# Embedding lookup, inner-product layer and MLP over 39 categorical fields

A Trainium2 kernel in raw Bass, and a series of changes to it. Each change is traced through the code, then its result is given.

The kernel scores 2048 rows in eight steps of 256. Fourteen small-table fields are looked up by one-hot matmuls against tables split into three bf16 parts, and the other 25 fields are gathered by indirect DMAs on the GPSIMD queue. The tensor engine transposes `x`, projects it with `wjh` and `wjl`, and runs the MLP; the scalar engine casts, squares and applies Relu; the vector engine builds one-hots, fills `x` and sums. Tables are staged through four `stage` slots that share memory with `x[2]` and `x[3]`, and the small-table ids pass through the single buffer `idb` into `idh`. Every order across engines comes from hand-written semaphore counts, and a static timetable fixes the instruction order of the steps inside the tensor, scalar and vector engines.

## The inputs

The reference program's inputs, by name, type and shape:

~~~text
dense_ctx: float32 [2048, 16]
ids: int32 [2048, 39]
tbl_0: float32 [125000, 64]
tbl_1: float32 [1250, 64]
tbl_2: float32 [1000, 64]
tbl_3: float32 [1000, 64]
tbl_4: float32 [1000, 64]
tbl_5: float32 [1000, 64]
tbl_6: float32 [1250, 64]
tbl_7: float32 [1250, 64]
tbl_8: float32 [1250, 64]
tbl_9: float32 [1000, 64]
tbl_10: float32 [1000, 64]
tbl_11: float32 [1250, 64]
tbl_12: float32 [1000, 64]
tbl_13: float32 [125000, 64]
tbl_14: float32 [12500, 64]
tbl_15: float32 [1250, 64]
tbl_16: float32 [1250, 64]
tbl_17: float32 [12500, 64]
tbl_18: float32 [125000, 64]
tbl_19: float32 [1000, 64]
tbl_20: float32 [1250, 64]
tbl_21: float32 [1000, 64]
tbl_22: float32 [12500, 64]
tbl_23: float32 [12500, 64]
tbl_24: float32 [1250, 64]
tbl_25: float32 [1250, 64]
tbl_26: float32 [1000, 64]
tbl_27: float32 [1250, 64]
tbl_28: float32 [1250, 64]
tbl_29: float32 [1250, 64]
tbl_30: float32 [1250, 64]
tbl_31: float32 [1250, 64]
tbl_32: float32 [12500, 64]
tbl_33: float32 [1250, 64]
tbl_34: float32 [1000, 64]
tbl_35: float32 [1250, 64]
tbl_36: float32 [1000, 64]
tbl_37: float32 [12500, 64]
tbl_38: float32 [12500, 64]
W_top1: float32 [144, 512]
b_top1: float32 [512]
W_top2: float32 [512, 256]
b_top2: float32 [256]
W_top3: float32 [256, 1]
L0_rec_inner_w: float32 [128, 39]
~~~

## The kernel

This version passes the check below.

~~~python
from contextlib import ExitStack
import concourse.bass as bass
import numpy as np
from concourse import mybir
F32 = mybir.dt.float32
BF16 = mybir.dt.bfloat16
F16 = mybir.dt.float16
F32R = mybir.dt.float32r
I32 = mybir.dt.int32
ALU = mybir.AluOpType
ACT = mybir.ActivationFunctionType
AX = mybir.AxisListType
P = 128
B, F, E, U = 2048, 39, 64, 128
D, H1, H2 = 16, 512, 256
TB = 128
NB = 2 * TB
STEPS = B // NB
KP = 125
PAIR_CH = [8] * 6 + [10]
PAIRS = len(PAIR_CH)
N_ONEHOT = 2 * PAIRS
MAX_CH = max(PAIR_CH)
PARTS = 3
J = 3
EG = 22
PITCH = J * EG
KT = J * F
UNITS = EG // 2
ORDER = [(g // 2, g % 2, j) for g in range(EG) for j in range(J) if g + EG * j < E]
QUADS = len(ORDER) // 4
FIRST_OF_UNIT = [min(n for n, o in enumerate(ORDER) if o[0] == u) for u in range(UNITS)] + [E]
XR = 4
SQ = 3
OHR = 3
STAGES = 4
HALVES = (slice(0, 4), slice(4, N_ONEHOT))
JOBS = [
    ("look", (0, 0), -0.9), ("look", (0, 1), -0.8), ("mlp", 0, 3), ("look", (1, 0), 3.5),
    ("look", (1, 1), 4.5), ("mlp", 1, 6.5), ("look", (2, 0), 7), ("look", (2, 1), 7),
    ("mlp", 2, 9.5), ("look", (3, 0), 10), ("look", (3, 1), 10.5), ("mlp", 3, 11.5),
    ("look", (4, 0), 12), ("look", (4, 1), 12.5), ("look", (5, 0), 13.5), ("look", (5, 1), 13.5),
    ("look", (6, 0), 15.5), ("look", (6, 1), 17),
]
assert len(JOBS) % 2 == 0
START = -4
TURN_AT = [-1.2, -1.2] + [2 * u - 4.3 for u in range(2, UNITS)]
TURN_LAG = 0.2
HIGH_LAG = -0.1
LOW_LAG = 0.5
QUAD_AT = [2 * ORDER[4 * q + 3][0] + ORDER[4 * q + 3][1] for q in range(QUADS)]
SQUARE_LAG = 0.1
ADD_LAG = 0.6
JOB_LAG = 0.4
FILL_LAG = 0.6
READ_LAG = -0.2
HOT_LEAD = 2.7
HOT_AT = [at - HOT_LEAD for kind, what, at in JOBS if kind == "look" and what[1] == 0]
CAST_AT = max(HOT_AT) + 1
def mlp_jobs(s):
    for n, (kind, part, at) in enumerate(JOBS):
        if kind == "mlp":
            yield n, max(at, EG - 0.6) if part >= 2 and isinstance(s, int) and s == STEPS - 1 else at
def last_in_ring(n, ring, slot):
    return max(m for m in range(n) if m % ring == slot)
def timetable(rows, s):
    steps = [(at + k * EG, k, name, n) for k in (-1, 0, 1) for at, name, n in rows(s + k)
             if START <= at + k * EG < START + EG]
    return [step[1:] for step in sorted(steps, key=lambda step: step[0])]
LOOKS = 2 * PAIRS
MLP_READS = [2, 4, 6, 7]
MLPS = MLP_READS[-1]
def build(nc, tables, ids, ids_by_field, dense_t, w_t, w1, b1, w2, b2, w3, out):
    with ExitStack() as ctx:
        def sb(name, shape, dt):
            return ctx.enter_context(nc.sbuf_tensor(name, shape, dt))
        def pb(name, shape, dt):
            return ctx.enter_context(nc.psum_tensor(name, shape, dt))
        def sem(name):
            return ctx.enter_context(nc.semaphore(name))
        x_all = sb("x_all", [P, 4, F * PITCH], F32)
        x = [x_all[:, k, :] for k in range(4)]
        x_slots = [t.rearrange("p (f c) -> p f c", c=PITCH) for t in x]
        stage = [x_all[0:KP, 2:4, :].rearrange("p k c -> p (k c)")[:, k * 2 * MAX_CH * E:][:, 0:2 * ch * E]
                 .rearrange("p (q c e) -> p q c e", q=2, c=ch)
                 for k, ch in [(n % STAGES, ch) for n, ch in enumerate(PAIR_CH)]]
        idx = [sb(f"idx{k}", [P, F], I32) for k in range(4)]
        idb = sb("idb", [KP, N_ONEHOT, NB], I32)
        idh = sb("idh", [KP, N_ONEHOT, NB], F16)
        onehot = [sb(f"onehot{k}", [KP, MAX_CH, 2, NB], BF16) for k in range(OHR)]
        table = [sb(f"table{k}", [KP, 2, ch, PARTS, E], BF16) for k, ch in enumerate(PAIR_CH)]
        row_no = {ch: sb(f"row_no{ch}", [KP, ch], F32) for ch in sorted(set(PAIR_CH))}
        xh = sb("xh", [KT, XR, 2, NB], F32R)
        xl = sb("xl", [KT, XR, 2, NB], F32R)
        wj = [sb(f"wj{j}", [KT, U], F32) for j in range(J)]
        wjh = [sb(f"wjh{j}", [KT, U], F32R) for j in range(J)]
        wjl = [sb(f"wjl{j}", [KT, U], F32R) for j in range(J)]
        ident = sb("ident", [P, P], F32)
        ones = sb("ones", [P, P], F32)
        sq = [sb(f"sq{k}", [P, 4 * NB], F32) for k in range(SQ)]
        acc_all = sb("acc_all", [P, 2, 4 * NB], F32)
        acc = [acc_all[:, k, :] for k in range(2)]
        z = [sb(f"z{k}", [P, NB], F32) for k in range(2)]
        dense = sb("dense", [P, B], F32R)
        dense_f = acc_all[0:D, :, :].rearrange("p k c -> p (k c)")
        y = [sb(f"y{k}", [1, NB], F32) for k in range(2)]
        w1z = sb("w1z", [P, H1], F32)
        w1d = sb("w1d", [P, H1], F32R)
        w2s = sb("w2s", [P, H1 // P, H2], F32)
        w3s = sb("w3s", [P, H2 // P], F32)
        b1s = sb("b1s", [P, H1 // P], F32)
        b2s = sb("b2s", [P, H2 // P], F32)
        h1 = sb("h1", [P, H1 // P, NB], F32)
        w1d_f = h1[0:D, 0:2, :].rearrange("p k c -> p (k c)")
        h2 = sb("h2", [P, H2 // P, NB], F32)
        delta = [pb(f"delta{k}", [P, 4 * NB], F32) for k in range(2)]
        turned = [pb(f"turned{k}", [P, 2, 2, TB], F32) for k in range(2)]
        side = [pb(f"side{k}", [P, 512], F32) for k in range(2)]
        idx_in = [sem(f"idx_in{k}") for k in range(4)]
        gathered = [sem(f"gathered{k}") for k in range(4)]
        idb_in = [sem(f"idb_in{half}") for half in range(2)]
        tables_in = [sem(f"tables_in{k}") for k in range(PAIRS)]
        wj_in = sem("wj_in")
        mlp_in = sem("mlp_in")
        rest_in = sem("rest_in")
        stored = [sem(f"stored{k}") for k in range(2)]
        pads_zero = sem("pads_zero")
        ones_set = sem("ones_set")
        wj_zero = sem("wj_zero")
        dense_zero = sem("dense_zero")
        ident_set = sem("ident_set")
        rows_set = sem("rows_set")
        part1 = sem("part1")
        rest1 = sem("rest1")
        part2 = sem("part2")
        split = sem("split")
        cast = sem("cast")
        hot = sem("hot")
        looked = sem("looked")
        filled = sem("filled")
        turned_up = sem("turned_up")
        xh_ready = sem("xh_ready")
        xl_ready = sem("xl_ready")
        dense_high = sem("dense_high")
        dense_low = sem("dense_low")
        wj_high = sem("wj_high")
        wj_low = sem("wj_low")
        projected = sem("projected")
        squared = sem("squared")
        summed = sem("summed")
        z_ready = sem("z_ready")
        mlp_done = sem("mlp_done")
        mlp_read = sem("mlp_read")
        out_row = out.rearrange("b o -> o b")
        at_units = lambda s: s * UNITS
        at_quads = lambda s: s * QUADS
        at_sums = lambda s: s * (QUADS - 1)
        at_looks = lambda s: (s + 1) * LOOKS
        at_pairs = lambda s: (s + 1) * PAIRS
        at_mlps = lambda s: (s - 1) * 4
        at_reads = lambda s: (s - 1) * MLPS
        def in_range(s, first=0, last=STEPS - 1):
            return not isinstance(s, int) or first <= s <= last
        def wait(eng, semaphore, value):
            if not isinstance(value, int) or value > 0:
                eng.wait_ge(semaphore, value)
        def supersteps(eng, step, first, last):
            assert (last - first) % 2 == 1
            with eng.Fori(0, (last - first + 1) // 2) as i:
                for k in range(2):
                    step(i * 2 + (first + k), (first + k) % 2)
        with nc.Block() as block:
            @block.sync
            def _(sp):
                def load_idx(s, k):
                    sp.dma_start(idx[k][:, :], ids[bass.ds((s * 2 + k % 2) * TB, TB), :]).then_inc(idx_in[k], 16)
                def load_idb(s):
                    for half, fields in enumerate(HALVES):
                        src = ids_by_field[fields, bass.ds(s * NB, NB)]
                        sp.dma_start(idb[:, fields, :], src.partition_broadcast(KP)).then_inc(idb_in[half], 16)
                load_idx(0, 0)
                load_idx(0, 1)
                load_idb(0)
                for k, ch in enumerate(PAIR_CH):
                    if k >= STAGES:
                        sp.wait_ge(split, k - STAGES + 1)
                    for q in range(2):
                        sp.dma_start(stage[k][:, q, :, :], tables[2 * k + q].rearrange("(p c) e -> p c e", c=ch)).then_inc(tables_in[k], 16)
                    if k == STAGES - 1:
                        sp.dma_start(dense_f[:, :], dense_t).then_inc(mlp_in, 16)
                        sp.dma_start(w1d_f[:, :], w1[P:P + D, :]).then_inc(mlp_in, 16)
                        sp.wait_ge(wj_zero, J)
                        for j in range(J):
                            sp.dma_start(wj[j][j:KT:J, :], w_t).then_inc(wj_in, 16)
                load_idx(1, 2)
                load_idx(1, 3)
                sp.wait_ge(cast, 2)
                load_idb(1)
                sp.dma_start(w1z[:, :], w1[0:P, :]).then_inc(rest_in, 16)
                sp.dma_start(w2s[:, :, :], w2.rearrange("(k p) n -> p k n", p=P)).then_inc(rest_in, 16)
                with nc.allow_non_contiguous_dma(reason="small vectors, once"):
                    sp.dma_start(w3s[:, :], w3.rearrange("(k p) o -> p (k o)", p=P)).then_inc(rest_in, 16)
                    sp.dma_start(b1s[:, :], b1.rearrange("(k p) -> p k", p=P)).then_inc(stored[0], 16)
                    sp.dma_start(b2s[:, :], b2.rearrange("(k p) -> p k", p=P)).then_inc(stored[1], 16)
                def step(s, p):
                    for k in (2 * p, 2 * p + 1):
                        sp.wait_ge(gathered[k], (s - p) * (8 * (F - N_ONEHOT)))
                        load_idx(s, k)
                    sp.wait_ge(cast, s * 2)
                    load_idb(s)
                supersteps(sp, step, 2, STEPS - 1)
                sp.wait_ge(cast, STEPS * 2)
                load_idb(STEPS - 1)
                for k in range(2):
                    sp.wait_ge(stored[k], 16 + 16 * (STEPS // 2))
            @block.gpsimd
            def _(pool):
                def gather(s, p, first=False):
                    if not first:
                        pool.wait_ge(turned_up, at_units(s - 1))
                    for k in (2 * p, 2 * p + 1):
                        pool.wait_ge(idx_in[k], 16 if first else s * 8 + (16 - 8 * p))
                        if not first:
                            pool.nop(nofuse=True)
                        for f in range(N_ONEHOT, F):
                            pool.indirect_dma_start(
                                x_slots[k][:, f, 0:E], None, tables[f],
                                bass.IndirectOffsetOnAxis(idx[k][:, f:f + 1], 0),
                            ).then_inc(gathered[k], 16)
                for ch, rows in row_no.items():
                    pool.iota(rows[:, :], [[1, ch]], base=0, channel_multiplier=ch,
                              allow_small_or_imprecise_dtypes=True).then_inc(rows_set, 1)
                pool.wait_ge(ones_set, 1)
                pool.affine_select(ident[:, :], ones[:, :], [[-1, P]], ALU.is_equal, 0.0,
                                   base=0, channel_multiplier=1).then_inc(ident_set, 1)
                gather(0, 0, first=True)
                pool.wait_ge(split, PAIRS)
                gather(1, 1, first=True)
                supersteps(pool, gather, 2, STEPS - 1)
            @block.tensor
            def _(pe):
                def free_bank(s, n):
                    known = isinstance(s, int)
                    for back in range(3):
                        for m in reversed(range(n if back == 0 else len(JOBS))):
                            kind, what = JOBS[m][:2]
                            there = not known or (s - back >= 1 if kind == "mlp" else -1 <= s - back < STEPS - 1)
                            if m % 2 == n % 2 and there:
                                if kind == "look":
                                    pe.wait_ge(filled, at_looks(s - back) + 2 * what[0] + what[1] + 1)
                                else:
                                    pe.wait_ge(mlp_read, at_reads(s - back) + MLP_READS[what])
                                return
                def look_up(s, n, k, h):
                    free_bank(s, n)
                    if h == 0:
                        pe.wait_ge(hot, at_pairs(s) + k + 1)
                    if isinstance(s, int) and s == -1 and h == 0:
                        pe.wait_ge(split, k + 1)
                    for q in range(2):
                        for c in range(PAIR_CH[k]):
                            mm = pe.matmul(side[n % 2][:, q * PARTS * E:(q + 1) * PARTS * E],
                                           onehot[k % OHR][:, c, q, h * TB:(h + 1) * TB],
                                           table[k][:, q, c, :, :].rearrange("p r e -> p (r e)"),
                                           start=c == 0, stop=c == PAIR_CH[k] - 1)
                    mm.then_inc(looked, 1)
                def mlp(s, n, part, p):
                    if part == 0:
                        pe.wait_ge(z_ready, s)
                    free_bank(s, n)
                    bank = side[n % 2]
                    if part < 2:
                        for m in range(2):
                            cols = slice((2 * part + m) * P, (2 * part + m + 1) * P)
                            o = bank[:, m * NB:(m + 1) * NB]
                            pe.matmul(o, w1z[:, cols], z[1 - p][:, :], start=True, stop=False)
                            mm = pe.matmul(o, w1d[:, cols], dense[:, bass.ds((s - 1) * NB, NB)],
                                           start=False, stop=True)
                    elif part == 2:
                        for m in range(2):
                            for k in range(H1 // P):
                                if m == 0:
                                    pe.wait_ge(mlp_read, at_reads(s) + k + 1)
                                mm = pe.matmul(bank[:, m * NB:(m + 1) * NB], w2s[:, k, m * P:(m + 1) * P],
                                               h1[:, k, :], start=k == 0, stop=k == H1 // P - 1)
                    else:
                        for k in range(H2 // P):
                            pe.wait_ge(mlp_read, at_reads(s) + MLP_READS[1] + k + 1)
                            mm = pe.matmul(bank[0:1, 0:NB], w3s[:, k:k + 1], h2[:, k, :],
                                           start=k == 0, stop=k == H2 // P - 1)
                    mm.then_inc(mlp_done, 1)
                def transpose(s, u, p):
                    if u == 0:
                        for k in (2 * p, 2 * p + 1):
                            pe.wait_ge(gathered[k], (s - p + 2) * (8 * (F - N_ONEHOT)))
                        pe.wait_ge(filled, at_looks(s))
                    wait(pe, xl_ready, at_units(s) + (u - 1 if u >= 2 else 0))
                    for g in range(2):
                        for h in range(2):
                            e0 = 2 * u + g
                            mm = pe.transpose(turned[u % 2][0:KT, g, h, :], x[2 * p + h][:, e0:e0 + EG * (KT - 1) + 1:EG],
                                              ident[:, :])
                    mm.then_inc(turned_up, 1)
                def project(s, group):
                    u, g = group // 2, group % 2
                    if g == 0:
                        pe.wait_ge(xl_ready, at_units(s) + u + 1)
                    for n in range(len(ORDER)):
                        if ORDER[n][:2] != (u, g):
                            continue
                        j = ORDER[n][2]
                        quad = n // 4
                        if n % 4 == 0:
                            wait(pe, squared, at_quads(s) + quad - 1)
                        o = delta[quad % 2][:, (n % 4) * NB:(n % 4 + 1) * NB]
                        pe.matmul(o, wjh[j][:, :], xh[:, u % XR, g, :], start=True, stop=False)
                        pe.matmul(o, wjh[j][:, :], xl[:, u % XR, g, :], start=False, stop=False)
                        mm = pe.matmul(o, wjl[j][:, :], xh[:, u % XR, g, :], start=False, stop=True)
                        if n % 4 == 3:
                            mm.then_inc(projected, 1)
                def rows(s):
                    todo = []
                    if in_range(s):
                        todo += [(TURN_AT[u] + TURN_LAG, "transpose", u) for u in range(UNITS)]
                        todo += [(g, "project", g) for g in range(EG)]
                    if in_range(s, last=STEPS - 2):
                        todo += [(at + JOB_LAG, "look up", n) for n, (kind, _, at) in enumerate(JOBS) if kind == "look"]
                    if in_range(s, first=1, last=STEPS):
                        todo += [(at + JOB_LAG, "mlp", n) for n, at in mlp_jobs(s)]
                    return todo
                def step(s, p):
                    for k, name, n in timetable(rows, s):
                        if name == "transpose":
                            transpose(s + k, n, (p + k) % 2)
                        elif name == "project":
                            project(s + k, n)
                        elif name == "look up":
                            look_up(s + k, n, *JOBS[n][1])
                        else:
                            mlp(s + k, n, JOBS[n][1], (p + k) % 2)
                pe.wait_ge(ident_set, 1)
                for n, (kind, what, _) in enumerate(JOBS):
                    if kind == "look":
                        look_up(-1, n, *what)
                pe.wait_ge(pads_zero, 2)
                pe.wait_ge(wj_low, J)
                step(-1, 1)
                step(0, 0)
                pe.wait_ge(pads_zero, 4)
                pe.wait_ge(dense_low, 4)
                pe.wait_ge(rest_in, 16 * 3)
                supersteps(pe, step, 1, STEPS - 2)
                step(STEPS - 1, 1)
                step(STEPS, 0)
            @block.scalar
            def _(act):
                def cast_ids(s, half):
                    fields = HALVES[half]
                    act.wait_ge(idb_in[half], s * 16 + 16)
                    if half == 0:
                        wait(act, hot, at_pairs(s - 1))
                    act.activation(idh[:, fields, :], idb[:, fields, :], ACT.Copy).then_inc(cast, 1)
                def free_xr(s, u):
                    last = u - XR if u >= XR else last_in_ring(UNITS, XR, u % XR)
                    wait(act, projected, at_quads(s if u >= XR else s - 1) + (FIRST_OF_UNIT[last + 1] - 1) // 4 + 1)
                def high_half(s, u):
                    act.wait_ge(turned_up, at_units(s) + u + 1)
                    free_xr(s, u)
                    act.activation(xh[:, u % XR, :, :], turned[u % 2][0:KT, :, :, :].rearrange("p g h b -> p g (h b)"),
                                   ACT.Copy).then_inc(xh_ready, 1)
                def square(s, quad, p):
                    act.wait_ge(projected, at_quads(s) + quad + 1)
                    if quad == 0:
                        to = acc[p]
                    else:
                        wait(act, summed, at_sums(s) + quad - 1 - (SQ - 1))
                        to = sq[(quad - 1) % SQ]
                    act.activation(to[:, :], delta[quad % 2][:, :], ACT.Square).then_inc(squared, 1)
                def read_mlp(s, n, part, p):
                    act.wait_ge(mlp_done, at_mlps(s) + part + 1)
                    bank = side[n % 2]
                    if part < 3:
                        to, bias = ((h1, b1s), (h1, b1s), (h2, b2s))[part]
                        for m in range(2):
                            k = 2 * part + m if part < 2 else m
                            act.activation(to[:, k, :], bank[:, m * NB:(m + 1) * NB], ACT.Relu,
                                           bias=bias[:, k:k + 1]).then_inc(mlp_read, 1)
                    else:
                        act.wait_ge(stored[1 - p], s * 8 + 8 * p)
                        act.activation(y[1 - p][:, :], bank[0:1, 0:NB], ACT.Copy).then_inc(mlp_read, 1)
                        act.wait_ge(mlp_read, at_reads(s) + MLPS)
                        act.dma_start(out_row[:, bass.ds((s - 1) * NB, NB)], y[1 - p][:, :]).then_inc(stored[1 - p], 16)
                def rows(s):
                    todo = []
                    if in_range(s):
                        todo += [(TURN_AT[u] + HIGH_LAG, "high half", u) for u in range(UNITS)]
                        todo += [(QUAD_AT[q] + SQUARE_LAG, "square", q) for q in range(QUADS)]
                    if in_range(s, first=1, last=STEPS):
                        todo += [(at + JOB_LAG + READ_LAG, "read mlp", n) for n, at in mlp_jobs(s)]
                    if in_range(s, last=STEPS - 2):
                        todo += [(CAST_AT + 0.1 * half, "cast ids", half) for half in range(2)]
                    return todo
                def step(s, p):
                    for k, name, n in timetable(rows, s):
                        if name == "high half":
                            high_half(s + k, n)
                        elif name == "square":
                            square(s + k, n, (p + k) % 2)
                        elif name == "read mlp":
                            read_mlp(s + k, n, JOBS[n][1], (p + k) % 2)
                        else:
                            cast_ids(s + k + 2, n)
                cast_ids(0, 0)
                cast_ids(0, 1)
                for k in range(PAIRS + 1):
                    if k < PAIRS:
                        act.wait_ge(tables_in[k], 32)
                        act.activation(table[k][:, :, :, 0, :], stage[k], ACT.Copy).then_inc(part1, 1)
                    if k:
                        act.wait_ge(rest1, k)
                        act.activation(table[k - 1][:, :, :, 1, :], stage[k - 1], ACT.Copy).then_inc(part2, 1)
                    if k == STAGES - 1:
                        act.wait_ge(wj_in, 16 * J)
                        for j in range(J):
                            act.activation(wjh[j][:, :], wj[j][:, :], ACT.Copy).then_inc(wj_high, 1)
                        act.wait_ge(mlp_in, 32)
                        act.wait_ge(dense_zero, 2)
                        act.activation(dense[0:D, :], dense_f[:, :], ACT.Copy).then_inc(dense_high, 1)
                        act.activation(dense[64:64 + D, :], dense_f[:, :], ACT.Copy).then_inc(dense_high, 1)
                        act.activation(w1d[0:D, :], w1d_f[:, :], ACT.Copy).then_inc(dense_high, 1)
                        act.activation(w1d[32:32 + D, :], w1d_f[:, :], ACT.Copy).then_inc(dense_high, 1)
                act.wait_ge(dense_low, 2)
                act.activation(dense[96:96 + D, :], dense[32:32 + D, :].bitcast(F32), ACT.Copy).then_inc(dense_low, 1)
                act.activation(w1d[96:96 + D, :], w1d[64:64 + D, :].bitcast(F32), ACT.Copy).then_inc(dense_low, 1)
                cast_ids(1, 0)
                cast_ids(1, 1)
                step(-1, 1)
                step(0, 0)
                for k in range(2):
                    act.wait_ge(stored[k], 16)
                supersteps(act, step, 1, STEPS - 2)
                step(STEPS - 1, 1)
                step(STEPS, 0)
            @block.vector
            def _(dve):
                def make_hot(s, k):
                    dve.wait_ge(cast, (s + 1) * 2 + (1 if 2 * k + 2 <= HALVES[0].stop else 2))
                    if k >= OHR:
                        dve.wait_ge(looked, at_looks(s) + 2 * (k - OHR) + 2)
                    elif not (isinstance(s, int) and s == -1):
                        dve.wait_ge(looked, at_looks(s - 1) + 2 * last_in_ring(PAIRS, OHR, k) + 2)
                    ch = PAIR_CH[k]
                    for c in range(ch):
                        ins = dve.tensor_scalar(onehot[k % OHR][:, c, :, :], idh[:, 2 * k:2 * k + 2, :],
                                                row_no[ch][:, c:c + 1], None, ALU.is_equal)
                    ins.then_inc(hot, 1)
                def low_half(s, u):
                    dve.wait_ge(xh_ready, at_units(s) + u + 1)
                    dve.tensor_tensor(xl[:, u % XR, :, :], turned[u % 2][0:KT, :, :, :].rearrange("p g h b -> p g (h b)"),
                                      xh[:, u % XR, :, :].bitcast(F32), ALU.subtract).then_inc(xl_ready, 1)
                def fill(s, n, k, h, p):
                    dve.wait_ge(looked, at_looks(s) + 2 * k + h + 1)
                    parts = side[n % 2][:, 0:2 * PARTS * E].rearrange("p (q r e) -> p q e r", q=2, r=PARTS)
                    dve.tensor_reduce(x_slots[2 * p + h][:, 2 * k:2 * k + 2, 0:E], parts, AX.X, ALU.add).then_inc(filled, 1)
                def add(s, quad, p):
                    if quad == 0:
                        return
                    dve.wait_ge(squared, at_quads(s) + quad + 1)
                    if quad > 1:
                        dve.wait_ge(summed, at_sums(s) + quad - 1)
                    dve.tensor_tensor(acc[p][:, :], acc[p][:, :], sq[(quad - 1) % SQ][:, :], ALU.add).then_inc(summed, 1)
                    if quad == QUADS - 1:
                        dve.wait_ge(summed, at_sums(s) + quad)
                        dve.tensor_reduce(z[p][:, :], acc[p][:, :].rearrange("p (e b) -> p b e", e=4), AX.X,
                                          ALU.add).then_inc(z_ready, 1)
                def rows(s):
                    todo = []
                    if in_range(s):
                        todo += [(TURN_AT[u] + LOW_LAG, "low half", u) for u in range(UNITS)]
                        todo += [(QUAD_AT[q] + ADD_LAG, "add", q) for q in range(QUADS)]
                    if in_range(s, last=STEPS - 2):
                        todo += [(at + FILL_LAG, "fill", n) for n, (kind, _, at) in enumerate(JOBS) if kind == "look"]
                        todo += [(HOT_AT[k], "make hot", k) for k in range(PAIRS)]
                    return todo
                def step(s, p):
                    for k, name, n in timetable(rows, s):
                        if name == "low half":
                            low_half(s + k, n)
                        elif name == "add":
                            add(s + k, n, (p + k) % 2)
                        elif name == "fill":
                            fill(s + k, n, *JOBS[n][1], (p + k + 1) % 2)
                        else:
                            make_hot(s + k, n)
                dve.memset(ones[:, :], 1.0).then_inc(ones_set, 1)
                for j in range(J):
                    dve.memset(wj[j][:, :], 0.0).then_inc(wj_zero, 1)
                for t in x_slots[0:2]:
                    dve.memset(t[:, :, E:PITCH], 0.0).then_inc(pads_zero, 1)
                dve.memset(w1d[:, :].bitcast(F32), 0.0).then_inc(dense_zero, 1)
                dve.memset(dense[:, :].bitcast(F32), 0.0).then_inc(dense_zero, 1)
                dve.wait_ge(rows_set, len(row_no))
                make_hot(-1, 0)
                make_hot(-1, 1)
                def fill_first(pair):
                    for n, (kind, what, _) in enumerate(JOBS):
                        if kind == "look" and what[0] == pair:
                            fill(-1, n, *what, 0)
                for k in range(PAIRS + 1):
                    if k < PAIRS:
                        dve.wait_ge(part1, k + 1)
                        dve.tensor_tensor(stage[k], stage[k], table[k][:, :, :, 0, :], ALU.subtract).then_inc(rest1, 1)
                    if k:
                        dve.wait_ge(part2, k)
                        dve.tensor_tensor(table[k - 1][:, :, :, 2, :], stage[k - 1], table[k - 1][:, :, :, 1, :],
                                          ALU.subtract).then_inc(split, 1)
                    if k == PAIRS - 2:
                        dve.wait_ge(wj_high, J)
                        for j in range(J):
                            dve.tensor_tensor(wjl[j][:, :], wj[j][:, :], wjh[j][:, :].bitcast(F32), ALU.subtract).then_inc(wj_low, 1)
                        dve.wait_ge(dense_high, 4)
                        dve.tensor_tensor(dense[32:32 + D, :], dense_f[:, :], dense[0:D, :].bitcast(F32), ALU.subtract).then_inc(dense_low, 1)
                        dve.tensor_tensor(w1d[64:64 + D, :], w1d_f[:, :], w1d[0:D, :].bitcast(F32), ALU.subtract).then_inc(dense_low, 1)
                    if k >= 2:
                        fill_first(k - 2)
                        if k < PAIRS:
                            make_hot(-1, k)
                fill_first(PAIRS - 1)
                dve.wait_ge(split, PAIRS)
                for t in x_slots[2:4]:
                    dve.memset(t[:, :, E:PITCH], 0.0).then_inc(pads_zero, 1)
                step(-1, 1)
                step(0, 0)
                supersteps(dve, step, 1, STEPS - 2)
                step(STEPS - 1, 1)
                step(STEPS, 0)
def kernel(**inputs):
    import concourse.bacc as bacc
    from concourse.bass_utils import run_bass_kernel_spmd as run
    nc = bacc.Bacc("TRN2", target_bir_lowering=False, num_devices=1)
    arrays = {}
    def put(name, a):
        a = np.ascontiguousarray(a)
        arrays[name] = a
        return nc.dram_tensor(name, a.shape, mybir.dt.from_np(a.dtype), kind="ExternalInput").ap()
    small = []
    for ch in PAIR_CH:
        small += [f for f in range(F) if inputs[f"tbl_{f}"].shape[0] == KP * ch and f not in small][:2]
    slots = small + [f for f in range(F) if f not in small]
    ids = np.asarray(inputs["ids"])
    tables = [put(f"tbl_{f}", inputs[f"tbl_{f}"]) for f in slots]
    args = [
        put("ids", ids[:, slots]),
        put("ids_by_field", ids[:, small].T),
        put("dense_t", np.asarray(inputs["dense_ctx"]).T),
        put("w_t", np.asarray(inputs["L0_rec_inner_w"])[:, slots].T),
    ]
    args += [put(n, inputs[n]) for n in ("W_top1", "b_top1", "W_top2", "b_top2", "W_top3")]
    out = nc.dram_tensor("out", (B, 1), F32, kind="ExternalOutput").ap()
    build(nc, tables, *args, out)
    r = run(nc, [arrays], core_ids=[0])
    return r.results[0]["out"]
~~~

## The check

Each version is built for the chip and then run in the instruction-level simulator with its race detector on. The run must end, and the outputs must be finite and agree with the reference within bounds. A version can fail by a data race (a PSUM bank conflict among them), a semaphore race, a deadlock, NaN or inf, wrong values, a read of memory that it has not written, or a refusal by the build. The simulator fills memory that was never written with NaN and refuses most reads of bytes that still belong to an earlier tile.

## Change 1, to the kernel above

~~~diff
--- before.py
+++ after.py
@@ -17,6 +17,7 @@
 NB = 2 * TB
 STEPS = B // NB
 KP = 125
+WIDE = (slice(0, 112), slice(112, KP))
 PAIR_CH = [8] * 6 + [10]
 PAIRS = len(PAIR_CH)
 N_ONEHOT = 2 * PAIRS
@@ -177,7 +178,8 @@
                 def load_idb(s):
                     for half, fields in enumerate(HALVES):
                         src = ids_by_field[fields, bass.ds(s * NB, NB)]
-                        sp.dma_start(idb[:, fields, :], src.partition_broadcast(KP)).then_inc(idb_in[half], 16)
+                        for rows in WIDE:
+                            sp.dma_start(idb[rows, fields, :], src.partition_broadcast(rows.stop - rows.start)).then_inc(idb_in[half], 16)
                 load_idx(0, 0)
                 load_idx(0, 1)
                 load_idb(0)
@@ -185,7 +187,8 @@
                     if k >= STAGES:
                         sp.wait_ge(split, k - STAGES + 1)
                     for q in range(2):
-                        sp.dma_start(stage[k][:, q, :, :], tables[2 * k + q].rearrange("(p c) e -> p c e", c=ch)).then_inc(tables_in[k], 16)
+                        for rows in WIDE:
+                            sp.dma_start(stage[k][rows, q, :, :], tables[2 * k + q].rearrange("(p c) e -> p c e", c=ch)[rows, :, :]).then_inc(tables_in[k], 16)
                     if k == STAGES - 1:
                         sp.dma_start(dense_f[:, :], dense_t).then_inc(mlp_in, 16)
                         sp.dma_start(w1d_f[:, :], w1[P:P + D, :]).then_inc(mlp_in, 16)
@@ -356,7 +359,7 @@
             def _(act):
                 def cast_ids(s, half):
                     fields = HALVES[half]
-                    act.wait_ge(idb_in[half], s * 16 + 16)
+                    act.wait_ge(idb_in[half], (s + 1) * (16 * len(WIDE)))
                     if half == 0:
                         wait(act, hot, at_pairs(s - 1))
                     act.activation(idh[:, fields, :], idb[:, fields, :], ACT.Copy).then_inc(cast, 1)
~~~

The change splits each load of `idb` and of `stage[k]` into two DMAs, for rows 0 to 111 and 112 to 124, and rewrites the wait on `idb_in[half]` in `cast_ids`. Two things are to be checked: whether the wait on `idb_in[half]` covers both row ranges of step `s`, and whether the wait on `tables_in[k]` covers every DMA into `stage[k]` before it is read.

`load_idb(s)` issues two DMAs per half, so each step adds 2 × 16 = 32 to `idb_in[half]`. `cast_ids` waits for `(s + 1) * (16 * len(WIDE))`, which is 32 at step 0 and 64 at step 1. `load_idb(1)` stands behind `sp.wait_ge(cast, 2)`, and later loads behind `sp.wait_ge(cast, s * 2)` or, for the last, `sp.wait_ge(cast, STEPS * 2)`, so no load of the next step is in flight while a wait is pending. The wait needs every increment of both row ranges and holds.

For `stage[0]`, two values of `q` with two row ranges each make four DMAs and 64 increments on `tables_in[0]`. SP issues them with no wait between them, and the scalar engine has `act.wait_ge(tables_in[k], 32)`.

The Trainium skill's page on DMA says that engines post their increments independently and that DMAs in flight on one semaphore fill each other's count. The value 32 can therefore come from any mix of the four. The activation then copies all of `stage[0]`, both fields, while rows of it may not have landed.

Verdict: it fails with a semaphore race.

Result: the version failed with a semaphore race.

~~~text
SemaphoreRace: Activation (I-3370) waits for semaphore $110 tables_in0 >= 32, which can be met by SP (I-58) (incremented it to 16), SP (I-59) (incremented it to 32) and also by SP (I-60) (incremented it to 48), SP (I-61) (incremented it to 64): on hardware the wait may pass after either.
~~~

## Change 2, to the kernel above

~~~diff
--- before.py
+++ after.py
@@ -17,6 +17,7 @@
 NB = 2 * TB
 STEPS = B // NB
 KP = 125
+WIDE = (slice(0, 112), slice(112, KP))
 PAIR_CH = [8] * 6 + [10]
 PAIRS = len(PAIR_CH)
 N_ONEHOT = 2 * PAIRS
@@ -177,7 +178,8 @@
                 def load_idb(s):
                     for half, fields in enumerate(HALVES):
                         src = ids_by_field[fields, bass.ds(s * NB, NB)]
-                        sp.dma_start(idb[:, fields, :], src.partition_broadcast(KP)).then_inc(idb_in[half], 16)
+                        for rows in WIDE:
+                            sp.dma_start(idb[rows, fields, :], src.partition_broadcast(rows.stop - rows.start)).then_inc(idb_in[half], 16)
                 load_idx(0, 0)
                 load_idx(0, 1)
                 load_idb(0)
@@ -185,7 +187,8 @@
                     if k >= STAGES:
                         sp.wait_ge(split, k - STAGES + 1)
                     for q in range(2):
-                        sp.dma_start(stage[k][:, q, :, :], tables[2 * k + q].rearrange("(p c) e -> p c e", c=ch)).then_inc(tables_in[k], 16)
+                        for rows in WIDE:
+                            sp.dma_start(stage[k][rows, q, :, :], tables[2 * k + q].rearrange("(p c) e -> p c e", c=ch)[rows, :, :]).then_inc(tables_in[k], 16)
                     if k == STAGES - 1:
                         sp.dma_start(dense_f[:, :], dense_t).then_inc(mlp_in, 16)
                         sp.dma_start(w1d_f[:, :], w1[P:P + D, :]).then_inc(mlp_in, 16)
@@ -356,7 +359,7 @@
             def _(act):
                 def cast_ids(s, half):
                     fields = HALVES[half]
-                    act.wait_ge(idb_in[half], s * 16 + 16)
+                    act.wait_ge(idb_in[half], (s + 1) * (16 * len(WIDE)))
                     if half == 0:
                         wait(act, hot, at_pairs(s - 1))
                     act.activation(idh[:, fields, :], idb[:, fields, :], ACT.Copy).then_inc(cast, 1)
@@ -414,7 +417,7 @@
                 cast_ids(0, 1)
                 for k in range(PAIRS + 1):
                     if k < PAIRS:
-                        act.wait_ge(tables_in[k], 32)
+                        act.wait_ge(tables_in[k], 2 * 16 * len(WIDE))
                         act.activation(table[k][:, :, :, 0, :], stage[k], ACT.Copy).then_inc(part1, 1)
                     if k:
                         act.wait_ge(rest1, k)
~~~

The change loads `idb` and `stage[k]` as two row ranges each, from `WIDE`, and writes the scalar engine's waits on `idb_in[half]` and `tables_in[k]` in terms of `len(WIDE)`. Two things are to be checked: whether the wait on `tables_in[k]` equals the sum of all increments for `stage[k]`, and whether `cast_ids` reads `idb` only after both row ranges of step `s` have landed.

For each `k`, the loop issues two values of `q` times two row ranges, four DMAs of 16 each, so `tables_in[k]` ends at 64. The scalar engine waits for `2 * 16 * len(WIDE)`, which is 64. Each `k` has its own semaphore, and the slices 0 to 111 and 112 to 124 together cover all 125 rows. The Trainium skill's DMA page says that only the full count means all data landed, and 64 is the full count, so the activation reads a complete `stage[k]`. A slot is reloaded only after `sp.wait_ge(split, k - STAGES + 1)`, and `split` comes from the subtraction that reads the slot last.

`load_idb(s)` adds 32 to each `idb_in[half]`, and `cast_ids` waits for `(s + 1) * (16 * len(WIDE))`. Nine loads are issued: steps 0 to 7, and step 7 again behind `sp.wait_ge(cast, STEPS * 2)`. The last cast, with `s` equal to 8, waits for 288 = 9 × 32. Each load after the first stands behind both casts of the step before, so every wait counts all loads through its own step and none of a later one, and the cast reads whole rows.

Verdict: it passes the check.

Result: the version passed the check.

## Change 3, on top of change 2

~~~diff
--- before.py
+++ after.py
@@ -359,7 +359,7 @@
             def _(act):
                 def cast_ids(s, half):
                     fields = HALVES[half]
-                    act.wait_ge(idb_in[half], (s + 1) * (16 * len(WIDE)))
+                    act.wait_ge(idb_in[half], s * 16 + 16)
                     if half == 0:
                         wait(act, hot, at_pairs(s - 1))
                     act.activation(idh[:, fields, :], idb[:, fields, :], ACT.Copy).then_inc(cast, 1)
~~~

The change sets the wait on `idb_in[half]` in `cast_ids` to `s * 16 + 16`, while `load_idb` issues one DMA per row range in `WIDE`. Two things are to be checked: whether that value implies that both row ranges of step `s` are in `idb`, and whether the `cast` waits keep `load_idb` from overwriting rows still to be read.

`load_idb(0)` issues, for half 0, one DMA for rows 0 to 111 and one for rows 112 to 124. Each adds 16 to `idb_in[0]`, so the step's full count is 32. `cast_ids(0, 0)` waits for `s * 16 + 16`, which is 16, and then reads `idb[:, fields, :]` over all 125 rows. No wait stands between the two DMAs. According to the Trainium skill's DMA page, engines post increments as they finish, and a later DMA on the same semaphore can fill the count of an earlier one. The 16 can come from the short DMA, the long one or a mix, so the activation may cast rows that have not landed.

From step 1 on the gap widens: the wait of step 1 is 32, which step 0's own loads already reach. The wait of step 0 comes earlier in the scalar engine's order, so the fault is met there first.

The `cast` waits do hold back the next load: `load_idb(1)` needs `cast` at 2, after both activations have read. They order the overwriting, but say nothing of rows the activation read too early.

Verdict: it fails with a semaphore race.

Result: the version failed with a semaphore race.

~~~text
SemaphoreRace: Activation (I-3366) waits for semaphore $108 idb_in0 >= 16, which can be met by SP (I-54) (incremented it to 16) and also by SP (I-55) (incremented it to 32): on hardware the wait may pass after either.
~~~

## Change 4, on top of change 2

~~~diff
--- before.py
+++ after.py
@@ -187,8 +187,7 @@
                     if k >= STAGES:
                         sp.wait_ge(split, k - STAGES + 1)
                     for q in range(2):
-                        for rows in WIDE:
-                            sp.dma_start(stage[k][rows, q, :, :], tables[2 * k + q].rearrange("(p c) e -> p c e", c=ch)[rows, :, :]).then_inc(tables_in[k], 16)
+                        sp.dma_start(stage[k][:, q, :, :], tables[2 * k + q].rearrange("(p c) e -> p c e", c=ch)).then_inc(tables_in[k], 16)
                     if k == STAGES - 1:
                         sp.dma_start(dense_f[:, :], dense_t).then_inc(mlp_in, 16)
                         sp.dma_start(w1d_f[:, :], w1[P:P + D, :]).then_inc(mlp_in, 16)
~~~

The change loads each field's part of `stage[k]` with one DMA over all `KP` rows, leaving `idb` split by `WIDE` and the scalar engine's waits as they are. Two things are to be checked: whether the increments of `tables_in[k]` reach the value that the scalar engine waits for, and whether `split` still protects a `stage` slot from being reloaded before its last read.

For each `k`, `for q in range(2):` issues one DMA per field with `.then_inc(tables_in[k], 16)`, so `tables_in[0]` reaches 2 × 16 = 32. The scalar engine first runs `cast_ids(0, 0)` and `cast_ids(0, 1)`, whose waits of 32 match the two row ranges per half. It then meets `act.wait_ge(tables_in[k], 2 * 16 * len(WIDE))` with `k` at 0, which asks for 64. The semaphore is 32 short.

`split` guards the slots in the right order: slot 0 is reloaded at `k = 4` behind `sp.wait_ge(split, k - STAGES + 1)`, and `split` follows the last read of the slot. That guard is sound, but it now joins the stall.

The scalar engine holds at 32 of 64, so `part1` stays 0. The vector engine holds at `dve.wait_ge(part1, k + 1)`, so `split` stays 0. SP holds at `split` >= 1, the tensor engine's first lookup at the same value, and GPSIMD at `split` >= 7. SP is past iteration 0, where `tables_in[0]` gets its increments, so the scalar engine never moves.

Verdict: it deadlocks.

Result: the version deadlocked.

~~~text
DeadlockException: Deadlock detected!
simulate(): machine quiescent with 62 timeline(s) still parked — deadlock:
  core 0 I-3356: parked on SemWait { wait: SyncWait { sync_type: semaphore, id: 110, ant_name: Some("tables_in0"), wait_mode: sem_ge_imm, wait_value: Some(64), wait_reg: None }, receive_overhead_ns: 8 }
  core 0 I-3358: parked on DeviceAcquire { device: Engine { engine: Activation, component: WAIT_STAGE }, role: OTHER, parts: DeviceParts { mask: 65535, mode: 0 } }
  core 0 I-3360: parked on DeviceAcquire { device: Engine { engine: Activation, component: WAIT_STAGE }, role: OTHER, parts: DeviceParts { mask: 65535, mode: 0 } }
  core 0 I-3362: parked on DeviceAcquire { device: Engine { engine: Activation, component: WAIT_STAGE }, role: OTHER, parts: DeviceParts { mask: 65535, mode: 0 } }
[cut]
~~~

## Change 5, on top of change 2

~~~diff
--- before.py
+++ after.py
@@ -187,8 +187,7 @@
                     if k >= STAGES:
                         sp.wait_ge(split, k - STAGES + 1)
                     for q in range(2):
-                        for rows in WIDE:
-                            sp.dma_start(stage[k][rows, q, :, :], tables[2 * k + q].rearrange("(p c) e -> p c e", c=ch)[rows, :, :]).then_inc(tables_in[k], 16)
+                        sp.dma_start(stage[k][:, q, :, :], tables[2 * k + q].rearrange("(p c) e -> p c e", c=ch)).then_inc(tables_in[k], 16)
                     if k == STAGES - 1:
                         sp.dma_start(dense_f[:, :], dense_t).then_inc(mlp_in, 16)
                         sp.dma_start(w1d_f[:, :], w1[P:P + D, :]).then_inc(mlp_in, 16)
@@ -417,7 +416,7 @@
                 cast_ids(0, 1)
                 for k in range(PAIRS + 1):
                     if k < PAIRS:
-                        act.wait_ge(tables_in[k], 2 * 16 * len(WIDE))
+                        act.wait_ge(tables_in[k], 32)
                         act.activation(table[k][:, :, :, 0, :], stage[k], ACT.Copy).then_inc(part1, 1)
                     if k:
                         act.wait_ge(rest1, k)
~~~

The change loads each field's part of `stage[k]` with one DMA over all `KP` rows and sets the wait on `tables_in[k]` to 32, leaving `idb` split by `WIDE`. Two things are to be checked: whether 32 is the full count of the DMAs into `stage[k]`, and whether the wait in `cast_ids` matches the increments that `load_idb` makes on `idb_in[half]`.

Iteration `k` issues two DMAs, `q = 0` and `q = 1`, each over all 125 rows of its half of `stage[k]` and each with `.then_inc(tables_in[k], 16)`. That is 32 in total, on a semaphore used for this `k` alone, and the scalar engine waits for 32. A smaller set of completions cannot reach the value, so the activation into `table[k][:, :, :, 0, :]` finds both fields landed. The reload of a slot still stands behind `sp.wait_ge(split, k - STAGES + 1)`.

`load_idb(s)` loops over the two slices of `WIDE`, so each half gains 32 per step. `cast_ids` waits for `(s + 1) * (16 * len(WIDE))`: 32 for step 0, 64 for step 1. The `cast` waits on SP hold every later load until both casts of the step before are done, so no foreign increment can fill a pending count. Steps 0 to 7 plus the repeated `load_idb(STEPS - 1)` make nine loads, 288 increments per half, and the last cast, with `s` equal to 8, asks for 9 × 32 = 288. Both counts agree with their waits.

Verdict: it passes the check.

Result: the version passed the check.

## Change 6, on top of change 2

~~~diff
--- before.py
+++ after.py
@@ -178,8 +178,7 @@
                 def load_idb(s):
                     for half, fields in enumerate(HALVES):
                         src = ids_by_field[fields, bass.ds(s * NB, NB)]
-                        for rows in WIDE:
-                            sp.dma_start(idb[rows, fields, :], src.partition_broadcast(rows.stop - rows.start)).then_inc(idb_in[half], 16)
+                        sp.dma_start(idb[:, fields, :], src.partition_broadcast(KP)).then_inc(idb_in[half], 16)
                 load_idx(0, 0)
                 load_idx(0, 1)
                 load_idb(0)
@@ -359,7 +358,7 @@
             def _(act):
                 def cast_ids(s, half):
                     fields = HALVES[half]
-                    act.wait_ge(idb_in[half], (s + 1) * (16 * len(WIDE)))
+                    act.wait_ge(idb_in[half], s * 16 + 16)
                     if half == 0:
                         wait(act, hot, at_pairs(s - 1))
                     act.activation(idh[:, fields, :], idb[:, fields, :], ACT.Copy).then_inc(cast, 1)
~~~

The change loads each half of `idb` with one DMA over all `KP` rows and sets the wait in `cast_ids` to `s * 16 + 16`, leaving `stage[k]` split by `WIDE`. Two things are to be checked: whether the wait on `idb_in[half]` matches the increments made through step `s`, and whether the wait on `tables_in[k]` equals the total from the DMAs into `stage[k]`.

`load_idb(s)` issues one DMA per half over all `KP` rows, adding 16 to `idb_in[half]`, and `cast_ids` waits for `s * 16 + 16`. Step 0 asks for 16 after one load, step 1 for 32 after two. `load_idb(1)` follows `sp.wait_ge(cast, 2)`, the loop's loads follow `sp.wait_ge(cast, s * 2)`, and the last load follows `sp.wait_ge(cast, STEPS * 2)`, so a new load starts only when both casts of the step before have read `idb`. The last cast, with `s` equal to 8, asks for 144. Loads of steps 0 to 7 and the final `load_idb(STEPS - 1)` give 9 × 16 = 144, so no wait is short and none can be filled by a later step.

For `stage[k]`, two values of `q` times two row ranges give four DMAs of 16, that is 64 on `tables_in[k]`. The scalar engine waits for `2 * 16 * len(WIDE)`, also 64, before it reads `stage[k]`. The ranges meet at row 112 and end at 125, so every row is written. From `k = 4` on, `split` holds each reload until the slot's last subtraction has finished.

Verdict: it passes the check.

Result: the version passed the check.
